# A change to a kernel

A Trainium2 kernel in raw Bass. Each change is traced through the code before it is run; then its result is given, and at the end why.

## The inputs

From the reference program:

~~~python
kernel_name = 'mk_adj_ffn_d1_adj_r2_70d53b'
~~~

The reference program's inputs, by name, type and shape:

~~~text
x: float32 [16, 512, 128]
adj: float32 [16, 512, 512]
L0_gnn_w_se: float32 [3, 128]
L0_gnn_b_se: float32 [3]
L0_gnn_conv1_w: float32 [128, 128, 1]
L0_gnn_bn1_g: float32 [128]
L0_gnn_bn1_b: float32 [128]
L0_gnn_bn1_m: float32 [128]
L0_gnn_bn1_v: float32 [128]
L0_gnn_conv2_w: float32 [128, 128, 17]
L0_gnn_bn2_g: float32 [128]
L0_gnn_bn2_b: float32 [128]
L0_gnn_bn2_m: float32 [128]
L0_gnn_bn2_v: float32 [128]
L0_gnn_w_msg: float32 [128, 128]
L0_gnn_b_msg: float32 [128]
L0_gnn_w_ih: float32 [384, 256]
L0_gnn_b_ih: float32 [384]
L0_gnn_w_hh: float32 [384, 128]
L0_gnn_b_hh: float32 [384]
L0_ffn_gamma: float32 [128]
L0_ffn_beta: float32 [128]
L0_ffn_Wr: float32 [128, 8]
L0_ffn_br: float32 [8]
L0_ffn_W1: float32 [8, 128, 256]
L0_ffn_b1: float32 [8, 256]
L0_ffn_W2: float32 [8, 256, 128]
L0_ffn_b2: float32 [8, 128]
~~~

## The kernel

This version passes the check below. Parts that the changes do not touch are left out, as marked.

~~~python
from contextlib import ExitStack
import numpy as np
import concourse.bass as bass
from concourse import mybir
F32 = mybir.dt.float32
F32R = mybir.dt.float32r
U32 = mybir.dt.uint32
I32 = mybir.dt.int32
ALU = mybir.AluOpType
ACT = mybir.ActivationFunctionType
AX = mybir.AxisListType
P = 128
GRAPHS = 16
NODES = 512
NT = NODES // P
# ... lines 16 to 20 left out
EXPERTS = 8
HALVES = 2
TOP = 2
EPS = 1e-5
TILE = 256
# ... lines 26 to 29 left out
DENSE = 2
ROUTED = GRAPHS - DENSE
TILES = ROUTED * NODES * TOP // TILE + EXPERTS - 1
STREAMED = SLOTS * (GRAPHS - FIRST)
LAST = TILES - STREAMED
# ... lines 35 to 43 left out
ROW = 144
R_W = P
R_ID = P + EXPERTS
DUMMY = EXPERTS * REGION
SE, CONV1, MSG = 0, 1, 2
CONV_A = 3
# ... lines 50 to 60 left out
HALF = NODES // 2
# ... lines 62 to 81 left out
X_OH = X_B2 + 1
XCOLS = X_B1 + 16
# ... lines 84 to 93 stand in the diff
TAB_FIRST = FIRST - 3
TAB_STEPS = 16
LAST_STEPS = 19
def constants():
    c = np.zeros((P, CCOLS), np.float32)
    c[:, C_ID:C_ID + P] = np.eye(P)
    c[:, C_TRI:C_TRI + P] = np.triu(np.ones((P, P)), 1)
# ... lines 101 to 105 left out
    c[:, C_IOTA:C_IOTA + EXPERTS] = np.arange(EXPERTS)
    c[:, C_IOTA + EXPERTS] = EXPERTS
    c[:, C_BASE:C_BASE + EXPERTS] = np.arange(EXPERTS) * REGION
    c[:, C_START:C_START + EXPERTS] = np.arange(EXPERTS) * REGION // P
    c[:, C_TID:C_TID + NT] = np.arange(P)[:, None] + P * np.arange(NT) - NODES
    c[:, C_STEP:C_STEP + LAST] = np.arange(LAST) * TILE
    c[:, C_TRI8:C_TRI8 + 64] = np.tril(np.ones((8, 8))).reshape(-1)
    c[:, C_OH:C_OH + 64] = np.eye(8).reshape(-1)
    return c
def pad_rows():
# ... lines 116 to 122 stand in the diff
    with ExitStack() as ctx:
        def sb(name, shape, dt=F32):
            return ctx.enter_context(nc.sbuf_tensor(name, shape, dt))
        def bank(name):
            return ctx.enter_context(nc.psum_tensor(name, [P, 512], F32))
        def sem(name):
# ... lines 129 to 147 left out
        xd_h = [sb(f"xd_h{i}", [P, NODES], F32R) for i in range(DENSE)]
        xd_l = [sb(f"xd_l{i}", [P, NODES], F32R) for i in range(DENSE)]
# ... lines 150 to 154 left out
        cst = sb("cst", [P, CCOLS])
        tri_r = sb("tri_r", [P, P], F32R)
# ... lines 157 to 165 stand in the diff
        ve = sb("ve", [P, 2 * NT])
        spare = sb("spare", [P, 2])
        rs = sb("rs", [P, 2 * NT])
# ... lines 169 to 172 left out
        xlT = sb("xlT", [P, NODES])
        xlT_h = sb("xlT_h", [P, NODES], F32R)
        xlT_l = sb("xlT_l", [P, NODES], F32R)
# ... lines 176 to 179 left out
        u_s = sb("u_s", [P, NODES], F32R)
        v_s = sb("v_s", [P, NODES], F32R)
        msg_t = sb("msg_t", [P, NT, P])
        ex = sb("ex", [P, NT, NODES])
        s_f, msg_f = (ex[:, j, :] for j in range(1, 3))
        xc_h = sb("xc_h", [P, NODES], F32R)
        xc_l = sb("xc_l", [P, NODES], F32R)
        nm_h, nm_l = (tile[:, :, :].rearrange("p h m -> p (h m)")[:, 0:NODES] for tile in (cv_h, cv_l))
        tr = sb("tr", [P, NODES])
        tz = sb("tz", [P, NODES])
        both = tz[:, 0:HALF]
# ... lines 191 to 202 stand in the diff
        pick = sb("pick", [P, NT, 2])
        gap = sb("gap", [P, NT])
# ... lines 205 to 245 left out
        G0, G1, G2, H0, H1, Y, C2, M = (bank(n) for n in ("G0", "G1", "G2", "H0", "H1", "Y", "C2", "M"))
        DIST = (G2, G1, G0, M)
        LOGITS, RANKS, COUNTS = C2[:, 0:32], C2[:, 32:64], C2[:, 64:64 + EXPERTS]
        XT, HID, YO = (H1, G2), (H0, G0), (Y, G1)
        w_loaded, w_hi_done, w_lo_done = (
            {name: sem(f"{what}_{name}") for name in parts} for what in ("w_loaded", "w_hi", "w_lo"))
        vec_loaded, ident_loaded, cst_loaded = sem("vec_loaded"), sem("ident_loaded"), sem("cst_loaded")
        conv_summed = sem("conv_summed")
        zeroed, rows_set, ones_set, half_set = sem("zeroed"), sem("rows_set"), sem("ones_set"), sem("half_set")
        dv_step, dv_pow = sem("dv_step"), sem("dv_pow")
        w1_loaded, w2_loaded, w1_hi, w12_ready, w12_stored = map(
            sem, ("w1_loaded", "w2_loaded", "w1_hi", "w12_ready", "w12_stored"))
        beta_set, pe_br, br_set, pe_b1, b1_set = map(sem, ("beta_set", "pe_br", "br_set", "pe_b1", "b1_set"))
        pads_stored, add_begun = sem("pads_stored"), sem("add_begun")
        x_ln_loaded, x_res_loaded, adj_loaded, out_set = map(
            sem, ("x_ln_loaded", "x_res_loaded", "adj_loaded", "out_set"))
        rows_out = [sem(f"rows_out{i}") for i in range(2)]
        pe_xnT, pe_xT, pe_conv1, pe_s, pe_msg, pe_router, pe_dist, pe_rank, pe_conv2, pe_msgT = map(
            sem, ("pe_xnT", "pe_xT", "pe_conv1", "pe_s", "pe_msg", "pe_router", "pe_dist", "pe_rank",
                  "pe_conv2", "pe_msgT"))
        pe_conv_s = sem("pe_conv_s")
        pe_nmp, pe_r, pe_z, pe_hn, pe_n, pe_outT = map(sem, ("pe_nmp", "pe_r", "pe_z", "pe_hn", "pe_n", "pe_outT"))
        xnT_f32, xlT_f32, h1_f32, s_f32, msg_f32, msg_done, gap_tanh, uv_hi, exp_done = map(
            sem, ("xnT_f32", "xlT_f32", "h1_f32", "s_f32", "msg_f32", "msg_done", "gap_tanh", "uv_hi", "exp_done"))
        both_f32, xc_hi, nmp_hi, r_tanh, z_tanh, gh_f32, n_tanh = map(
            sem, ("both_f32", "xc_hi", "nmp_hi", "r_tanh", "z_tanh", "gh_f32", "n_tanh"))
        ln1_step, xl_ready, ln2_step, nb_done, xn_ready, x1_ready, rstd = map(
            sem, ("ln1_step", "xl_ready", "ln2_step", "nb_done", "xn_ready", "x1_ready", "rstd"))
        xlT_hi, xlT_split, odd_hi, odd_split = map(sem, ("xlT_hi", "xlT_split", "odd_hi", "odd_split"))
        rt_step, uv_split, a_prod, xc_pre, xc_split = map(
# ... lines 276 to 281 stand in the diff
        xt_in = [sem(f"xt_in{i}") for i in range(RING)]
        w_in = [sem(f"w_in{i}") for i in range(RING)]
        pe_xtT, xT_hi, xT_split, pe_h, gelu_done, pe_y, yT_done, pe_yT, own_step, own_done, y_done, added = map(
            sem, ("pe_xtT", "xT_hi", "xT_split", "pe_h", "gelu_done", "pe_y", "yT_done", "pe_yT", "own_step",
# ... lines 286 to 292 left out
        def flat(tile):
            return tile[:, :, :].rearrange("p t d -> p (t d)")
# ... lines 295 to 297 left out
        def x1_of(d):
            return x1 if d < ROUTED else x1_d[d - ROUTED]
# ... lines 300 to 333 left out
        def _(sp):
# ... lines 335 to 346 left out
            sp.dma_start(x_ln[:], x_v[1]).then_inc(x_ln_loaded, 16)
            sp.dma_start(w1_raw[:], weights[:, W1 * P:(W1 + 16) * P]).then_inc(w1_loaded, 16)
            sp.dma_start(w_s[:, :, X_W2:X_W2 + 2 * P].bitcast(F32),
                         weights[:, W2 * P:(W2 + 16) * P].rearrange("p (e h) -> p e h", e=EXPERTS)).then_inc(w2_loaded, 16)
            sp.dma_start(routed[DUMMY:DUMMY + TAKEN, :], pads[0:TAKEN, :]).then_inc(pads_stored, 16)
            sp.dma_start(out[TOKENS:TOKENS + TAKEN, :], pads[0:TAKEN, 0:P]).then_inc(out_set, 16)
            def tile_loads(j, at, e):
                sp.dma_start(xt[j][:], routed[bass.ds(at, TILE), :].rearrange("(t p) c -> p t c", p=P)).then_inc(
                    xt_in[j], 16)
                sp.dma_start(w_t[j][:].bitcast(F32), w_all[bass.ds(e, 1), :, :].rearrange("e p h -> p (e h)")).then_inc(
# ... lines 357 to 361 left out
            def dense_loads(k):
# ... lines 363 to 366 left out
                sp.dma_start(wd[k % DENSE_BUFFERS][:].bitcast(F32), w_all[e, :, :]).then_inc(
                    wd_in[k % DENSE_BUFFERS], 16)
            def iteration(g, tail, more, moe):
# ... lines 370 to 375 left out
                if g == 1:
# ... lines 377 to 383 stand in the diff
                    if moe:
                        batch_load(g, 3)
                    if d < ROUTED:
                        sp.dma_start(out_v[d], x1[:]).then_inc(out_set, 16)
                if g < GRAPHS - 2:
                    sp.wait_ge(xl_ready, g + 2)
                    sp.dma_start(x_ln[:], x_v[g + 2]).then_inc(x_ln_loaded, 16)
                if more:
                    sp.wait_ge(a_prod, NT * g + NT)
# ... lines 393 to 399 stand in the diff
                if FIRST - 1 <= g < GRAPHS - 1:
# ... lines 401 to 405 left out
                if g == FIRST + 1:
                    sp.dma_start(routed[DUMMY + TAKEN:, :], pads[TAKEN:, :]).then_inc(pads_stored, 16)
                    sp.dma_start(out[TOKENS + TAKEN:, :], pads[TAKEN:, 0:P]).then_inc(pads_stored, 16)
# ... lines 409 to 412 left out
            sp.wait_ge(tab_step, TAB_STEPS * (ROUTED - 1 - TAB_FIRST) + LAST_STEPS)
            for e in range(EXPERTS):
                at = sp.value_load(t_pad[0:1, e:e + 1], min_val=e * REGION, max_val=e * REGION + TOKENS)
                sp.dma_start(routed[bass.ds(at, TILE), :], pads[0:TILE, :]).then_inc(pads_stored, 16)
            for i in range(2):
                sp.wait_ge(rows_out[i], 16 * NT * TOP * ((ROUTED + 1 - i) // 2))
# ... lines 419 to 441 left out
        def _(pe):
# ... lines 443 to 447 left out
            def transposes(psum, tile):
                for t in range(NT):
                    last = pe.transpose(psum[:, t * P:(t + 1) * P], tile[:, t * P:(t + 1) * P], ident)
                return last
            def row_transposes(psum, tile, blocks):
                for t in range(blocks):
                    last = pe.transpose(psum[:, t * P:(t + 1) * P], tile[:, t, 0:P], ident)
                return last
            def conv_sum(a, b):
                for i in range(a, b):
                    w = CONV_S + i if i < TAPS_B else CONV_A + i
                    last = product(C2[:, 0:HALF], w, cv_h[:, 2, i:i + HALF], cv_l[:, 2, i:i + HALF],
# ... lines 460 to 462 left out
            def conv_diff(a, b):
                for k in range(a, b):
                    h, i = divmod(k, TAPS_A)
                    last = product(C2[:, h * HALF:(h + 1) * HALF], CONV_A + k, cv_h[:, h, i:i + HALF],
# ... lines 467 to 476 left out
            def hidden_products(psum, w, x_h, x_l):
                for h in range(HALVES):
# ... lines 479 to 481 left out
                    last = pe.matmul(half, w[:, (2 + h) * P:(3 + h) * P], x_h, start=False, stop=True)
# ... lines 483 to 496 left out
            def second(m, w):
# ... lines 498 to 500 left out
                for h in range(HALVES):
                    last = pe.matmul(YO[bank_set(m)][:, 0:TILE], w[:, X_W2 + h * P:X_W2 + (h + 1) * P].bitcast(F32),
                                     ge[m % 2][:, h, :], start=(h == 0), stop=(h == HALVES - 1))
                last.then_inc(pe_y, 1)
            def back(m):
                pe.wait_ge(yT_done, m + 1)
                for t in range(TT):
                    last = pe.transpose(YO[bank_set(m)][:, TILE + t * P:TILE + (t + 1) * P],
                                        yT[m % 2][:, t * P:(t + 1) * P], ident)
                last.then_inc(pe_yT, 1)
            def first(g):
# ... lines 512 to 514 left out
                product(G0[:], CONV1, xlT_h[:], xlT_l[:]).then_inc(pe_conv1, 1)
# ... lines 516 to 522 left out
            def iteration(g, tail, more, moe):
# ... lines 524 to 530 left out
                        back(tile_of(g, j)[0] - 1)
                def tile_b(j):
# ... lines 533 to 538 stand in the diff
                                         start=True, stop=True)
                    last.then_inc(pe_b1, 1)
# ... lines 541 to 544 left out
                pe.wait_ge(odd_split, g + 1)
                if tail:
# ... lines 547 to 554 stand in the diff
                pe.wait_ge(xlT_f32, g + 1)
                transposes(M, msg_f).then_inc(pe_msgT, 1)
# ... lines 557 to 565 left out
                pe.wait_ge(uv_split, g + 1)
                dist(0)
                dist(1)
                if tail:
                    pe.wait_ge(x1_ready, d + 1)
                dist(2)
                pe.wait_ge(msg_done, g + 1)
                dist(3)
                tile_a(1)
# ... lines 575 to 581 stand in the diff
                if is_graph(g, 0):
                    pe.wait_ge(w_lo_done["gates"], 1)
# ... lines 584 to 601 stand in the diff
                for j in range(NT):
                    pe.wait_ge(a_prod, NT * g + j + 1)
                    last = pe.matmul(G0[:], msg_t[:, j, :], ex[:, j, :], start=(j == 0), stop=(j == NT - 1))
                last.then_inc(pe_nmp, 1)
# ... lines 606 to 609 left out
                if tail and d < ROUTED:
                    pe.wait_ge(rt_step, router_first(d) + ROUTER_PRE)
                    pe.matmul(COUNTS, ones_r[:], pre[:, NT, :], start=True, stop=True)
# ... lines 613 to 623 left out
                if tail:
                    pe.wait_ge(rt_step, router_first(d) + (ROUTER_STEPS - 2 if d < ROUTED else 1))
# ... lines 626 to 630 left out
            def idle(count):
                for _ in range(count):
                    pe.matmul(Y[:], ones_r[:], xc_h[:], start=True, stop=True)
            pe.wait_ge(ones_set, 1)
            idle(IDLE_TURN)
# ... lines 636 to 641 stand in the diff
            idle(IDLE_FIRST)
            pe.wait_ge(w_lo_done["first"], 1)
# ... lines 644 to 651 left out
            for i in range(-2, len(items) + 1):
# ... lines 653 to 664 left out
                    back(items[i - 1][0])
                if 0 <= i < len(items):
# ... lines 667 to 681 stand in the diff
        def _(act):
            def w_hi_part(name):
# ... lines 684 to 688 left out
                nc.scalar.copy(w_hi[:, first * P:(first + blocks) * P], raw).then_inc(w_hi_done[name], 1)
            def turned(n, s=0, before=None):
                act.wait_ge(pe_xtT, n + 1)
                if n >= 2:
                    act.wait_ge(pe_h, n - 1 if before is None else before + 1)
                nc.scalar.copy(xT_h[n % 2][:], XT[s][:, 0:TILE]).then_inc(xT_hi, 1)
            def gelu(m, w):
# ... lines 696 to 698 left out
                for h in range(HALVES):
                    last = nc.scalar.activation(ge[m % 2][:, h, :], HID[bank_set(m)][:, h * TILE:(h + 1) * TILE], ACT.Gelu,
                                                bias=w[:, X_B1 + h:X_B1 + h + 1].bitcast(F32))
                last.then_inc(gelu_done, 1)
# ... lines 703 to 708 left out
            def normalized_rows(d):
# ... lines 710 to 713 left out
                    act.wait_ge(zeroed, 3)
                for t in range(NT):
# ... lines 716 to 721 stand in the diff
            def turned_hi(graph):
                act.wait_ge(pe_xT, graph + 1)
                nc.scalar.copy(xlT_h[:], M[:]).then_inc(xlT_hi, 1)
            def first(g):
# ... lines 726 to 728 left out
                nc.scalar.activation(h1[:, PAD:PAD + NODES], G0[:], ACT.Relu, scale=dv[:, D_SC1:D_SC1 + 1],
                                     bias=dv[:, D_BI1:D_BI1 + 1]).then_inc(h1_f32, 1)
            def iteration(g, tail, more, moe):
# ... lines 732 to 750 left out
                nc.scalar.copy(u_s[0:96, :], s_f[0:96, :])
                nc.scalar.copy(v_s[0:64, :], s_f[0:64, :])
                nc.scalar.copy(v_s[96:P, :], s_f[96:P, :]).then_inc(uv_hi, 1)
                tile_gelu(0)
                tile_turned(1)
                act.wait_ge(pe_msg, g + 1)
# ... lines 757 to 769 stand in the diff
                act.wait_ge(pe_msgT, g + 1)
                nc.scalar.copy(flat(msg_t), M[:]).then_inc(msg_done, 1)
# ... lines 772 to 778 left out
                tile_gelu(1)
                tile_turned(2)
# ... lines 781 to 788 stand in the diff
                                     bias=dv[:, D_N:D_N + 1]).then_inc(gh_f32, 1)
# ... lines 790 to 796 left out
                nc.scalar.copy(nm_h, G0[:]).then_inc(nmp_hi, 1)
                tile_results(2)
                if tail:
# ... lines 800 to 824 left out
            for i in range(-2, len(items)):
# ... lines 826 to 835 left out
                        gelu(item[0], wd[item[4] % DENSE_BUFFERS])
# ... lines 837 to 846 stand in the diff
                    gap_weights(d)
        @block.gpsimd
        def _(pool):
# ... lines 850 to 915 left out
            pool.wait_ge(out_set, 16 * (ROUTED + 1))
# ... lines 917 to 921 left out
        def _(dve):
            def w_lo_part(name):
# ... lines 924 to 926 left out
                nc.vector.tensor_tensor(w_lo[:, cols], raw, w_hi[:, cols].bitcast(F32),
                                        ALU.subtract).then_inc(w_lo_done[name], 1)
            def split(src, dst_h, dst_l, hi_done, lo_done, g):
                nc.vector.tensor_copy(dst_h, src).then_inc(hi_done, 1)
                dve.wait_ge(hi_done, g + 1)
                nc.vector.tensor_tensor(dst_l, src, dst_h.bitcast(F32), ALU.subtract).then_inc(lo_done, 1)
            def stack(tile, src, pattern, a=0, b=P):
                return nc.vector.scalar_tensor_tensor(out=tile[a:b, :], in0=tile[a:b, :].bitcast(F32),
                                                      scalar=cst[a:b, pattern:pattern + 1], in1=src[a:b, :],
                                                      op0=ALU.mult, op1=ALU.add)
            def over(ap, axis, shape):
                return ap.unsqueeze(axis).broadcast_to(shape)
            def small_tables():
# ... lines 940 to 943 left out
                dve.wait_ge(pe_br, 1)
# ... lines 945 to 950 stand in the diff
                for t in range(NT):
                    last = nc.vector.bn_stats(st[:, which, t, :], src[:, t, :])
                last.then_inc(step, 1)
                dve.wait_ge(step, 3 * g + 1)
                carry_wait()
                for t in range(NT):
                    last = nc.vector.bn_aggr(mv[:, which, t, :], st[:, which, t, :])
                last.then_inc(step, 1)
                dve.wait_ge(step, 3 * g + 2)
                nc.vector.tensor_scalar(ve[:, which * NT:(which + 1) * NT], mv[:, which, :, 1], scale, bias, ALU.mult,
                                        ALU.add).then_inc(step, 1)
            def roots(g, a, b):
                first = (2 + 3 * ROOT_STEPS) * g
                root, square, half = rs[:, a:b], rt_t[:, a:b], rt_h[:, a:b]
                if a == 0:
                    dve.wait_ge(ln2_step, 3 * g)
# ... lines 967 to 970 left out
                nc.vector.tensor_scalar(half, ve[:, a:b], -0.5, None, ALU.mult).then_inc(root_step, 1)
                for i in range(ROOT_STEPS):
# ... lines 973 to 975 left out
                    nc.vector.tensor_tensor(square, root, root, ALU.mult).then_inc(root_step, 1)
                    yield
                    dve.wait_ge(root_step, done + 1)
                    nc.vector.tensor_tensor(square, square, half, ALU.mult).then_inc(root_step, 1)
                    yield
                    dve.wait_ge(root_step, done + 2)
                    nc.vector.scalar_tensor_tensor(out=root, in0=square, scalar=1.5, in1=root, op0=ALU.add,
                                                   op1=ALU.mult).then_inc(root_step, 1)
# ... lines 984 to 991 left out
            def normalize_x(graph):
                if graph == 0:
                    dve.wait_ge(rstd, 1)
                for t in range(NT):
                    last = nc.vector.tensor_scalar(xl[:, t, :], x_ln[:, t, :], mv[:, 1, t, 0:1],
                                                   rs[:, NT + t:NT + t + 1], ALU.subtract, ALU.mult)
                last.then_inc(xl_ready, 1)
            def split_lo(graph):
                dve.wait_ge(xlT_hi, graph + 1)
                nc.vector.tensor_tensor(xlT_l[:], M[:], xlT_h[:].bitcast(F32), ALU.subtract).then_inc(xlT_split, 1)
            def router_steps(d):
                done = [0]
                def step(instruction, wait=True):
                    done[0] += 1
                    instruction.then_inc(rt_step, 1)
                    if wait:
# ... lines 1008 to 1015 stand in the diff
                    step(last)
                    step(nc.vector.tensor_tensor(gap[:], top[:, :, 0], top[:, :, 1], ALU.subtract), wait=False)
                    assert done[0] == ROUTER_GAP
                    for t in range(NT):
                        last = nc.vector.max_index(top_i[:, t, :], top[:, t, :], lg[:, t, :])
                    step(last)
# ... lines 1022 to 1024 left out
                    step(nc.vector.tensor_tensor(hots, over(cst[:, C_IOTA:C_IOTA + EXPERTS], 1, [P, NT * 2, EXPERTS]),
                                                 over(picks, 2, [P, NT * 2, EXPERTS]), ALU.is_equal))
# ... lines 1027 to 1071 left out
                def step(instruction, wait=True, beside=None):
                    done[0] += 1
                    instruction.then_inc(tab_step, 1)
                    if wait:
                        if beside:
                            next(beside, None)
                        dve.wait_ge(tab_step, first + done[0])
# ... lines 1079 to 1128 left out
            def tile_lo(n, s=0):
                dve.wait_ge(xT_hi, n + 1)
                nc.vector.tensor_tensor(xT_l[n % 2][:], XT[s][:, 0:TILE], xT_h[n % 2][:].bitcast(F32),
                                        ALU.subtract).then_inc(xT_split, 1)
            def own_weight(n, j, loads):
                dve.wait_ge(w_in[j], loads)
                dve.wait_ge(xt_in[j], loads)
                nc.vector.tensor_tensor(pick_w[n % 4][:], xt[j][:, :, R_W:R_W + EXPERTS],
                                        over(w_t[j][:, X_OH:X_OH + EXPERTS].bitcast(F32), 1, [P, TT, EXPERTS]),
                                        ALU.mult).then_inc(own_step, 1)
# ... lines 1139 to 1143 left out
            def weigh(n, m=None):
# ... lines 1145 to 1148 left out
                nc.vector.tensor_tensor(y, YO[bank_set(m)][:, TILE:2 * TILE].rearrange("p (t d) -> p t d", t=TT),
                                        over(own_w[n % 4][:], 2, [P, TT, P]), ALU.mult).then_inc(y_done, 1)
            def dense_weigh(m, q, e, u, k, before):
                if before is None:
                    dve.wait_ge(xn_ready, ROUTED + q + 1)
                    dve.wait_ge(rt_step, router_first(ROUTED + q + 1))
# ... lines 1155 to 1157 left out
                for i in range(TT):
                    t = u * TT + i
                    last = nc.vector.scalar_tensor_tensor(
                        out=x1_d[q][:, t, :], in0=YO[bank_set(m)][:, TILE + i * P:TILE + (i + 1) * P],
# ... lines 1162 to 1180 stand in the diff
                nc.vector.scalar_tensor_tensor(out=nb[:], in0=mv[:, 0, :, 0], scalar=-1.0, in1=rs[:, 0:NT],
                                               op0=ALU.mult, op1=ALU.mult).then_inc(nb_done, 1)
            def first(g):
                dve.wait_ge(h1_f32, g + 1)
                split(h1[:, 1:PADDED:2], cv_h[:, 2, :], cv_l[:, 2, :], odd_hi, odd_split, g)
            def differences(g):
                nc.vector.tensor_tensor(diff[:, 0, :], h1[:, 0:PADDED:2], h1[:, 1:PADDED:2], ALU.subtract)
                nc.vector.tensor_tensor(diff[:, 1, :], h1[:, 2:PADDED + 2:2], h1[:, 1:PADDED:2],
                                    ALU.subtract).then_inc(diff_f32, 1)
                dve.wait_ge(diff_f32, g + 1)
                split(diff[:], cv_h[:, 0:2, :], cv_l[:, 0:2, :], diff_hi, diff_split, g)
            def iteration(g, tail, more, moe):
# ... lines 1193 to 1197 left out
                if is_graph(g, 1):
                    dve.wait_ge(w1_hi, 1)
                    nc.vector.scalar_tensor_tensor(
                        out=w_s[:, :, 2 * P:4 * P], in0=w1_raw[:].rearrange("p (e h) -> p e h", e=EXPERTS),
                        scalar=vec[:, V_GAMMA:V_GAMMA + 1], in1=w_s[:, :, 0:2 * P].bitcast(F32), op0=ALU.mult,
                        op1=ALU.subtract).then_inc(w12_ready, 1)
# ... lines 1204 to 1227 left out
                if is_graph(g, 0):
                    statistics_x(1)
# ... lines 1230 to 1236 stand in the diff
                    table_of(d - 1)[1](of_rows)
                    for _ in of_rows:
                        pass
                else:
                    all_roots(g, 0 if tail else NT, 2 * NT if more else NT)
                if tail:
# ... lines 1243 to 1247 left out
                for j in range(NT):
                    dve.wait_ge(exp_done, NT * g + j + 1)
                    nc.vector.tensor_tensor(ex[:, j, :], ex[:, j, :], adj[:, j, :], ALU.mult).then_inc(a_prod, 1)
                tile_split(2)
                tile_own(1)
# ... lines 1253 to 1259 stand in the diff
                dve.wait_ge(pe_conv2, g + 1)
                dve.wait_ge(xc_base, g + 1)
                nc.vector.scalar_tensor_tensor(out=pairs, in0=C2[:].rearrange("p (h m) -> p m h", h=2),
                                               scalar=dv[:, D_SC2:D_SC2 + 1], in1=pairs, op0=ALU.mult,
# ... lines 1264 to 1270 left out
                nc.vector.scalar_tensor_tensor(out=xc_l[:], in0=xc[:], scalar=0.0, in1=xc_h[:].bitcast(F32),
                                               op0=ALU.max, op1=ALU.subtract).then_inc(xc_split, 1)
                if tail:
                    choose()
                    if d >= ROUTED:
                        dense_split(d - ROUTED)
                dve.wait_ge(nmp_hi, g + 1)
                nc.vector.tensor_tensor(nm_l, G0[:], nm_h.bitcast(F32), ALU.subtract).then_inc(nmp_split, 1)
                tile_split(3)
                tile_own(2)
                if tail:
                    place()
                    if TAB_FIRST <= d < ROUTED:
                        count()
                dve.wait_ge(r_tanh, g + 1)
                dve.wait_ge(gh_f32, g + 1)
# ... lines 1287 to 1299 stand in the diff
                tile_split(4)
                tile_own(3)
# ... lines 1302 to 1309 stand in the diff
            nc.vector.memset(ones_r[:].bitcast(F32), 1.0)
# ... lines 1311 to 1316 left out
            nc.vector.tensor_scalar(dv[:, D_P1:D_P2 + 1], vec[:, V_V1:V_V2 + 1], EPS, None, ALU.add).then_inc(dv_step, 1)
# ... lines 1318 to 1321 left out
            nc.vector.tensor_scalar(wr_g[:], vec[:, V_WR:V_WR + EXPERTS], vec[:, V_GAMMA:V_GAMMA + 1], None,
                                    ALU.mult).then_inc(beta_set, 1)
            nc.vector.tensor_scalar(dv[:, D_N:D_N + 1], vec[:, V_HH + 2:V_HH + 3], 0.5, None,
                                    ALU.mult).then_inc(dv_step, 1)
# ... lines 1326 to 1330 left out
            nc.vector.tensor_tensor(dv[:, D_SC1:D_SC2 + 1], vec[:, V_G1:V_G2 + 1], dv[:, D_P1:D_P2 + 1],
                                    ALU.mult).then_inc(dv_step, 1)
            dve.wait_ge(dv_step, 4)
            nc.vector.tensor_tensor(dv[:, D_BI1:D_BI2 + 1], vec[:, V_M1:V_M2 + 1], dv[:, D_SC1:D_SC2 + 1],
                                    ALU.mult).then_inc(dv_step, 1)
            dve.wait_ge(dv_step, 5)
            nc.vector.tensor_tensor(dv[:, D_BI1:D_BI2 + 1], vec[:, V_B1:V_B2 + 1], dv[:, D_BI1:D_BI2 + 1],
                                    ALU.subtract).then_inc(dv_step, 1)
# ... lines 1339 to 1354 left out
            for i in range(-2, len(items) + 1):
# ... lines 1356 to 1360 left out
                if i >= 1:
# ... lines 1362 to 1364 left out
                    else:
                        half = (item[1], item[3])
# ... lines 1367 to 1373 stand in the diff
                        next(of_rows)
                if i == AT_SUM + 3:
# ... lines 1376 to 1378 left out
                if i == AT_NORM + 1:
                    dense_split(DENSE - 1)
                if i == AT_ROUTE + 1:
                    choose(M[:, 0:NT * EXPERTS])
                if i == AT_ROUTE + 2:
                    place()
def kernel(**inputs):
# ... lines 1386 to 1425 left out
    v[:, V_WR:V_WR + EXPERTS] = e["Wr"]
# ... lines 1427 to 1432 stand in the diff
        "consts": constants(),
        "pads": pad_rows(),
# ... lines 1435 to 1437 left out
    routed = nc.dram_tensor("routed", (DUMMY + LAST * TILE, ROW), F32, kind="Internal").ap()
    w_all = nc.dram_tensor("w_all", (EXPERTS, P, XCOLS), F32, kind="Internal").ap()
    out = nc.dram_tensor("out", (TOKENS + LAST * TILE, P), F32, kind="ExternalOutput").ap()
    gnn_moe(nc, *args, routed, w_all, out)
    result = run_bass_kernel_spmd(nc, [arrays], core_ids=[0])
    return result.results[0]["out"][0:TOKENS].reshape(a["x"].shape)
~~~

## The check

Each version is built for the chip and then run in the instruction-level simulator with its race detector on. The run must end, and the outputs must be finite and agree with the reference within bounds. A version can fail by a data race, a semaphore race, a deadlock, NaN or inf, wrong values, a read of memory that it has not written, or a refusal by the build. The simulator fills memory that was never written with NaN and refuses most reads of bytes that still belong to an earlier tile.

## Change 1, to the kernel above

~~~diff
--- before.py
+++ after.py
@@ -84,10 +84,10 @@
 DENSE_BUFFERS = 3
 ROOT_STEPS = 3
 ROOT_MAGIC = 0x5F3759DF
-ROUTER_GAP = 3
-ROUTER_PRE = 12
-ROUTER_STEPS = 20
-DENSE_STEPS = 9
+ROUTER_GAP = 4
+ROUTER_PRE = 13
+ROUTER_STEPS = 21
+DENSE_STEPS = 10
 AT_SUM, AT_ROWS, AT_NORM, AT_ROUTE = 2, 7, 9, 11
 ROOT_PART = 5
 IDLE_TURN, IDLE_FIRST, IDLE_CONV = 13, 4, 10
@@ -116,7 +116,7 @@
     r = np.zeros((LAST * TILE, ROW), np.float32)
     r[:, R_ID] = (TOKENS + np.arange(LAST * TILE)).astype(np.uint32).view(np.float32)
     return r
-def gnn_moe(nc, x, adj_t, weights, vectors, consts, pads, routed, w_all, out):
+def gnn_moe(nc, x, x_t, adj_t, weights, vectors, consts, pads, routed, w_all, out):
     x_v = x.rearrange("g (t p) d -> g p t d", p=P)
     adj_v = adj_t.rearrange("g (t p) n -> g p t n", p=P)
     out_v = out[0:TOKENS, :].rearrange("(g t p) d -> g p t d", p=P, t=NT)
@@ -157,9 +157,10 @@
         ones_r = sb("ones_r", [P, P], F32R)
         minus_half = sb("minus_half", [P, NT])
         wr_g = sb("wr_g", [P, EXPERTS])
+        wr_c = sb("wr_c", [P, EXPERTS])
         br_b = sb("br_b", [P, EXPERTS])
         x_ln = sb("x_ln", [P, NT, P])
-        x_res = sb("x_res", [P, NT, P])
+        x_res = sb("x_res", [P, NODES])
         adj = sb("adj", [P, NT, NODES])
         st = sb("st", [P, 2, NT, 6])
         mv = sb("mv", [P, 2, NT, 2])
@@ -191,12 +192,14 @@
         gh = sb("gh", [P, NODES])
         gr = sb("gr", [P, NODES])
         nn = sb("nn", [P, NODES])
+        x1T = sb("x1T", [P, NODES])
         xc = nn
         x1 = sb("x1", [P, NT, P])
         x1_d = [sb(f"x1_d{i}", [P, NT, P]) for i in range(DENSE - 1)] + [x1]
         w_d = [sb(f"w_d{i}", [P, NT, EXPERTS]) for i in range(DENSE)]
         rows = [sb(f"row{i}", [P, NT, ROW]) for i in range(2)]
         xnT = sb("xnT", [P, NODES])
+        lg_s = sb("lg_s", [P, NT, EXPERTS])
         lg = sb("lg", [P, NT, EXPERTS])
         top = sb("top", [P, NT, 8])
         top_i = sb("top_i", [P, NT, 8], U32)
@@ -276,6 +279,7 @@
             sem, ("rt_step", "uv_split", "a_prod", "xc_pre", "xc_split"))
         diff_f32, diff_hi, diff_split = map(sem, ("diff_f32", "diff_hi", "diff_split"))
         nmp_split, gate_step, gru_step, xc_base = map(sem, ("nmp_split", "gate_step", "gru_step", "xc_base"))
+        x1T_half, x1T_ready, wr_summed, wr_set = map(sem, ("x1T_half", "x1T_ready", "wr_summed", "wr_set"))
         root_step = sem("root_step")
         tab_step, xd_hi, xd_split = map(sem, ("tab_step", "xd_hi", "xd_split"))
         wd_in = [sem(f"wd_in{i}") for i in range(DENSE_BUFFERS)]
@@ -377,7 +381,7 @@
                     sp.wait_ge(w12_ready, 2)
                     sp.dma_start(w_all.rearrange("e p h -> p e h"), w_s[:].bitcast(F32)).then_inc(w12_stored, 16)
                 if moe:
-                    sp.wait_ge(gru_step, 3 * d + 3)
+                    sp.wait_ge(x1T_ready, d + 1)
                     batch_load(g, 2)
                 if tail:
                     sp.wait_ge(x1_ready, d + 1)
@@ -393,7 +397,7 @@
                     sp.dma_start(adj[:], adj_v[g + 1]).then_inc(adj_loaded, 16)
                 if FIRST - 1 <= g < GRAPHS - 1:
                     sp.wait_ge(tab_step, TAB_STEPS * (g - 1 - TAB_FIRST))
-                sp.dma_start(x_res[:], x_v[g]).then_inc(x_res_loaded, 16)
+                sp.dma_start(x_res[:], x_t[g]).then_inc(x_res_loaded, 16)
                 if g == FIRST - 1:
                     sp.wait_ge(w12_stored, 16)
                     sp.wait_ge(pads_stored, 16)
@@ -533,6 +537,7 @@
                     if moe:
                         second(tile_of(g, j)[0], w_t[tile_of(g, j)[1]])
                 if is_graph(g, 1):
+                    pe.wait_ge(wr_set, 1)
                     pe.wait_ge(w1_loaded, 16)
                     for n in range(16):
                         last = pe.matmul(H0[:, n:n + 1], w1_raw[:, n * P:(n + 1) * P], vec[:, V_BETA:V_BETA + 1],
@@ -547,8 +552,8 @@
                     pe.wait_ge(gate_step, 2 * d + 2)
                 conv_sum(0, 5)
                 if tail:
-                    pe.wait_ge(gru_step, 3 * d + 3)
-                    transposes(G0, gr).then_inc(pe_outT, 1)
+                    pe.wait_ge(x1T_ready, d + 1)
+                    transposes(G0, x1T).then_inc(pe_outT, 1)
                 conv_sum(5, TAPS_A)
                 tile_b(0)
                 pe.wait_ge(msg_f32, g + 1)
@@ -575,7 +580,7 @@
                 conv_diff(4, 14)
                 tile_b(1)
                 conv_diff(14, TAPS)
-                if tail:
+                if tail and d >= ROUTED:
                     pe.wait_ge(xn_ready, d + 1)
                     pe.wait_ge(exp_done, NT * g + 3)
                     row_transposes(G0, rows[d % 2], NT).then_inc(pe_xnT, 1)
@@ -584,18 +589,18 @@
                 pe.wait_ge(exp_done, NT * g + NT)
                 product(G1[:], HH + 1, xlT_h[:], xlT_l[:], stop=False)
                 product(G2[:], HH, xlT_h[:], xlT_l[:], stop=False)
-                if tail:
-                    pe.wait_ge(xnT_f32, d + 1)
+                if tail and d >= ROUTED:
+                    pe.wait_ge(xnT_f32, d - ROUTED + 1)
                 product(G0[:], HH + 2, xlT_h[:], xlT_l[:]).then_inc(pe_hn, 1)
                 if more:
                     pe.wait_ge(xl_ready, g + 2)
                     transposes(M, flat(xl)).then_inc(pe_xT, 1)
                 tile_a(2)
                 if tail:
-                    pe.wait_ge(xnT_f32, d + 1)
+                    pe.wait_ge(x1T_ready, d + 1)
                     pe.wait_ge(xc_pre, g + 1)
                     for t in range(NT):
-                        last = pe.matmul(LOGITS[:, t * EXPERTS:(t + 1) * EXPERTS], xnT[:, t * P:(t + 1) * P], wr_g[:],
+                        last = pe.matmul(LOGITS[:, t * EXPERTS:(t + 1) * EXPERTS], x1T[:, t * P:(t + 1) * P], wr_c[:],
                                          start=True, stop=True)
                     last.then_inc(pe_router, 1)
                 pe.wait_ge(gh_f32, g + 1)
@@ -636,6 +641,7 @@
             pe.wait_ge(beta_set, 2)
             pe.matmul(H0[:, 16:16 + EXPERTS], beta_b[:], vec[:, V_WR:V_WR + EXPERTS], start=True,
                       stop=True).then_inc(pe_br, 1)
+            pe.matmul(H0[:, 32:32 + EXPERTS], ones_r[:].bitcast(F32), wr_g[:], start=True, stop=True).then_inc(wr_summed, 1)
             pe.wait_ge(ident_loaded, 16)
             pe.wait_ge(xl_ready, 1)
             transposes(M, flat(xl)).then_inc(pe_xT, 1)
@@ -667,15 +673,15 @@
                     item = items[i]
                     second(item[0], w_t[item[2]] if is_tile(item) else wd[item[4] % DENSE_BUFFERS])
                 if i == AT_SUM:
-                    pe.wait_ge(gru_step, 3 * g + 3)
-                    transposes(M, gr).then_inc(pe_outT, 1)
+                    pe.wait_ge(x1T_ready, g + 1)
+                    transposes(M, x1T).then_inc(pe_outT, 1)
                 if i == AT_NORM:
                     pe.wait_ge(xn_ready, g + 1)
                     row_transposes(C2, rows[g % 2], NT).then_inc(pe_xnT, 1)
                 if i == AT_ROUTE:
-                    pe.wait_ge(xnT_f32, g + 1)
+                    pe.wait_ge(x1_ready, g + 1)
                     for t in range(NT):
-                        last = pe.matmul(M[:, t * EXPERTS:(t + 1) * EXPERTS], xnT[:, t * P:(t + 1) * P], wr_g[:],
+                        last = pe.matmul(M[:, t * EXPERTS:(t + 1) * EXPERTS], x1T[:, t * P:(t + 1) * P], wr_c[:],
                                          start=True, stop=True)
                     last.then_inc(pe_router, 1)
         @block.scalar
@@ -716,6 +722,11 @@
                     last = nc.scalar.activation(rows[d % 2][:, t, 0:P], x1_of(d)[:, t, :], ACT.Identity, scale=rs[:, t:t + 1],
                                                 bias=nb[:, t:t + 1])
                 last.then_inc(xn_ready, 1)
+            def states(d, out_t):
+                act.wait_ge(pe_outT, d + 1)
+                if x1_of(d) is x1:
+                    act.wait_ge(out_set, 16 * min(d, ROUTED) + 16)
+                nc.scalar.copy(flat(x1_of(d)), out_t[:]).then_inc(x1_ready, 1)
             def gap_weights(d):
                 act.wait_ge(rt_step, router_first(d) + ROUTER_GAP)
                 nc.scalar.activation(gap_t[:], gap[:], ACT.Tanh, scale=0.5).then_inc(gap_tanh, 1)
@@ -757,13 +768,15 @@
                 nc.scalar.activation(msg_f, G1[:], ACT.Relu, bias=vec[:, V_BM:V_BM + 1]).then_inc(msg_f32, 1)
                 act.wait_ge(xlT_split, g + 1)
                 if tail:
-                    act.wait_ge(gru_step, 3 * d + 1)
+                    act.wait_ge(gru_step, 2 * d + 1)
                 nc.scalar.copy(xlT[:], M[:]).then_inc(xlT_f32, 1)
+                if tail:
+                    states(d, G0)
                 if is_graph(g, 0):
                     w_hi_part("gates")
                 act.wait_ge(pe_conv_s, g + 1)
                 if tail:
-                    act.wait_ge(gru_step, 3 * d + 3)
+                    act.wait_ge(x1T_ready, d + 1)
                 nc.scalar.activation(both, C2[:, 0:HALF], ACT.Identity, scale=dv[:, D_SC2:D_SC2 + 1],
                                      bias=dv[:, D_BI2:D_BI2 + 1]).then_inc(both_f32, 1)
                 tile_results(0)
@@ -781,8 +794,8 @@
                 if tail:
                     normalized_rows(d)
                 tile_results(1)
-                if tail:
-                    act.wait_ge(pe_xnT, d + 1)
+                if tail and d >= ROUTED:
+                    act.wait_ge(pe_xnT, d - ROUTED + 1)
                     nc.scalar.copy(xnT[:], G0[:]).then_inc(xnT_f32, 1)
                 act.wait_ge(pe_hn, g + 1)
                 nc.scalar.activation(gh[:], G0[:], ACT.Identity, scale=0.5,
@@ -837,10 +850,12 @@
                 if i >= 0:
                     item = items[i]
                     results(item[0], w_t[item[2]] if is_tile(item) else wd[item[4] % DENSE_BUFFERS])
+                if i == AT_SUM:
+                    states(d, M)
                 if i == AT_ROWS:
                     normalized_rows(d)
                 if i == AT_NORM:
-                    act.wait_ge(pe_xnT, d + 1)
+                    act.wait_ge(pe_xnT, DENSE)
                     act.wait_ge(xd_split, DENSE - 1)
                     nc.scalar.copy(xnT[:], C2[:]).then_inc(xnT_f32, 1)
                 if i == AT_ROUTE + 1:
@@ -945,6 +960,9 @@
                 nc.vector.tensor_tensor(br_b[:], H0[:, 16:16 + EXPERTS], vec[:, V_BR:V_BR + EXPERTS],
                                         ALU.add).then_inc(br_set, 1)
                 dve.wait_ge(br_set, 1)
+                dve.wait_ge(wr_summed, 1)
+                nc.vector.scalar_tensor_tensor(out=wr_c[:], in0=H0[:, 32:32 + EXPERTS], scalar=-1.0 / P, in1=wr_g[:],
+                                               op0=ALU.mult, op1=ALU.add).then_inc(wr_set, 1)
             def carry_wait():
                 nc.vector.memset(spare[:], 0.0)
             def statistics(src, which, step, g, scale, bias):
@@ -1008,8 +1026,9 @@
                         dve.wait_ge(rt_step, router_first(d) + done[0])
                 def choose(logits=LOGITS):
                     dve.wait_ge(pe_router, d + 1)
-                    step(nc.vector.tensor_tensor(lg[:], logits.rearrange("p (t e) -> p t e", t=NT),
-                                                 over(br_b[:], 1, [P, NT, EXPERTS]), ALU.add))
+                    step(nc.vector.tensor_tensor(lg_s[:], logits.rearrange("p (t e) -> p t e", t=NT),
+                                                 over(rs[:, 0:NT], 2, [P, NT, EXPERTS]), ALU.mult))
+                    step(nc.vector.tensor_tensor(lg[:], lg_s[:], over(br_b[:], 1, [P, NT, EXPERTS]), ALU.add))
                     carry_wait()
                     for t in range(NT):
                         last = nc.vector.max(top[:, t, :], lg[:, t, :])
@@ -1162,19 +1181,11 @@
                         scalar=w_d[q][:, t, e:e + 1], in1=x1_d[q][:, t, :], op0=ALU.mult, op1=ALU.add)
                 last.then_inc(y_done, 1)
             def dense_split(q):
-                dve.wait_ge(xnT_f32, ROUTED + q + 1)
+                dve.wait_ge(xnT_f32, q + 1)
                 nc.vector.tensor_copy(xd_h[q][:], xnT[:]).then_inc(xd_hi, 1)
                 dve.wait_ge(xd_hi, q + 1)
                 nc.vector.tensor_tensor(xd_l[q][:], xnT[:], xd_h[q][:].bitcast(F32), ALU.subtract).then_inc(xd_split, 1)
-            def residual_sum(d, out_t):
-                dve.wait_ge(pe_outT, d + 1)
-                dve.wait_ge(x_res_loaded, 16 * d + 16)
-                if x1_of(d) is x1:
-                    dve.wait_ge(out_set, 16 * min(d, ROUTED) + 16)
-                if d > 0:
-                    dve.wait_ge(xn_ready, d)
-                nc.vector.scalar_tensor_tensor(out=flat(x1_of(d)), in0=out_t[:], scalar=0.5, in1=flat(x_res), op0=ALU.mult,
-                                               op1=ALU.add).then_inc(x1_ready, 1)
+            def state_statistics(d):
                 dve.wait_ge(x1_ready, d + 1)
                 statistics(x1_of(d), 0, ln2_step, d, 1.0 + EPS, EPS * EPS)
             def shift(d):
@@ -1230,7 +1241,7 @@
                     w_lo_part("gates")
                     small_tables()
                 if tail:
-                    residual_sum(d, G0)
+                    state_statistics(d)
                 tile_own(0)
                 if TAB_FIRST < d <= ROUTED:
                     of_rows = roots(g, 0, 2 * NT if more else NT)
@@ -1253,7 +1264,7 @@
                 dve.wait_ge(both_f32, g + 1)
                 dve.wait_ge(xlT_f32, g + 1)
                 if tail:
-                    dve.wait_ge(gru_step, 3 * d + 3)
+                    dve.wait_ge(x1T_ready, d + 1)
                 pairs = xc[:].rearrange("p (m h) -> p m h", h=2)
                 nc.vector.tensor_tensor(pairs, xlT[:].rearrange("p (m h) -> p m h", h=2),
                                         both.unsqueeze(2).broadcast_to([P, HALF, 2]), ALU.add).then_inc(xc_base, 1)
@@ -1287,13 +1298,15 @@
                 nc.vector.scalar_tensor_tensor(out=tr[:], in0=tr[:], scalar=1.0, in1=gh[:], op0=ALU.add,
                                                op1=ALU.mult).then_inc(gate_step, 1)
                 dve.wait_ge(z_tanh, g + 1)
-                if tail:
-                    dve.wait_ge(pe_outT, d + 1)
                 nc.vector.scalar_tensor_tensor(out=gr[:], in0=tz[:], scalar=1.0, in1=xlT[:], op0=ALU.add,
                                                op1=ALU.mult).then_inc(gru_step, 1)
                 if more:
                     first(g + 1)
                 tile_weigh(2)
+                dve.wait_ge(gru_step, 2 * g + 1)
+                dve.wait_ge(x_res_loaded, 16 * g + 16)
+                nc.vector.scalar_tensor_tensor(out=gr[:], in0=gr[:], scalar=0.5, in1=x_res[:], op0=ALU.mult,
+                                               op1=ALU.add).then_inc(x1T_half, 1)
                 dve.wait_ge(pe_n, g + 1)
                 dve.wait_ge(gate_step, 2 * g + 1)
                 nc.vector.tensor_tensor(tr[:], tr[:], C2[:], ALU.add).then_inc(gate_step, 1)
@@ -1302,8 +1315,12 @@
                 dve.wait_ge(n_tanh, g + 1)
                 nc.vector.scalar_tensor_tensor(out=tz[:], in0=tz[:], scalar=-1.0, in1=nn[:], op0=ALU.add,
                                                op1=ALU.mult).then_inc(gru_step, 1)
-                dve.wait_ge(gru_step, 3 * g + 2)
-                nc.vector.tensor_tensor(gr[:], gr[:], tz[:], ALU.subtract).then_inc(gru_step, 1)
+                if tail:
+                    dve.wait_ge(pe_router, d + 1)
+                dve.wait_ge(gru_step, 2 * g + 2)
+                dve.wait_ge(x1T_half, g + 1)
+                nc.vector.scalar_tensor_tensor(out=x1T[:], in0=tz[:], scalar=-0.5, in1=gr[:], op0=ALU.mult,
+                                               op1=ALU.add).then_inc(x1T_ready, 1)
                 tile_weigh(3)
                 if more:
                     differences(g + 1)
@@ -1367,7 +1384,7 @@
                         dense_weigh(*item, sums.get(half))
                         sums[half] = item[0]
                 if i == AT_SUM + 1:
-                    residual_sum(d, M)
+                    state_statistics(d)
                 if i == AT_SUM + 2:
                     of_rows = roots(GRAPHS, 0, NT)
                     for _ in range(ROOT_PART):
@@ -1427,6 +1444,7 @@
     v[:, V_EB2:V_EB2 + EXPERTS] = e["b2"].T
     arrays = {
         "x": np.ascontiguousarray(a["x"]),
+        "x_t": np.ascontiguousarray(a["x"].transpose(0, 2, 1)),
         "adj_t": np.ascontiguousarray(a["adj"].transpose(0, 2, 1)),
         "weights": w,
         "vectors": v,
~~~

### Trace

1. Hunks in order.
 - Constants: ROUTER_GAP 4, ROUTER_PRE 13, ROUTER_STEPS 21, DENSE_STEPS 10.
 - `gnn_moe` and `arrays` gain `x_t`, second in both. Its shape is [16, 128, 512].
 - SBUF: `wr_c` (32 B per partition), `x1T` (2048 B), `lg_s` (128 B). `x_res` keeps its bytes.
 - Semaphores `x1T_half, x1T_ready, wr_summed, wr_set`.
 - SP: batch gate becomes `x1T_ready`; `x_res` loads `x_t[g]`.
 - PE: `wr_set` wait at graph 1; G0 and M transposes take `x1T`; `pe_xnT` only for d >= 14; router uses `x1T` and `wr_c`; one extra matmul into H0[:, 32:40].
 - ACT: `states(d)` copies G0 or M to x1.
 - DVE: `wr_c`, the extra router step, `state_statistics`, the residual folded into the GRU, and a lost `xn_ready` wait.

2. Algebra. Old: 0.5*(gr - tz) + x. New: `gr` = 0.5*gr + x_res, then `x1T` = -0.5*tz + gr. These are equal. `x_t` is x transposed to (g, d, n), so `x_t[g]` is [128, 512] with columns in node order t*128+p, the order the block transposes give. Router: xn·wr_g = rs*(x1·wr_g - mean*sum(wr_g)) = rs * x1·(wr_g - sum/128). `scalar=-1.0 / P` with `ones_r` as stationary gives that sum on every partition. The identity holds.

3. Router step counts. Steps are mult 1, add 2, max 3, subtract 4, which matches `assert done[0] == ROUTER_GAP`. The PE wait for dense graphs at `router_first(d) + 1` frees C2; step 1 is still the instruction that reads LOGITS. The mult has one PSUM input and one SBUF input broadcast to [P, NT, EXPERTS], which is legal for VectorE. `step` waits before `lg_s` is read.

4. H0 bank. Could the new matmul write H0[:, 32:40] while DVE reads H0[:, 16:24]? The Trainium skill's PSUM page makes the hazard per bank and quadrant, so disjoint columns do not help, and `pe_br` fires one matmul earlier. The read is in `small_tables`, called inside DVE `iteration(0)`. `first(0)`, whose printed body waits `h1_f32` 1, must come before that iteration, because iterations only call `first(g + 1)`. `h1_f32` comes from ACT after `pe_conv1`, a PE product issued after the `transposes(M, flat(xl))` that follows the new matmul. Matmuls complete in program order by the TensorE page, so that chain separates the two. On the other side, `pe.wait_ge(wr_set, 1)` precedes the graph 1 writes to H0, and it also covers the first router read of `wr_c`. `wr_g` is covered by `pe.wait_ge(beta_set, 2)`.

5. DVE now waits `x_res_loaded` 16*g+16 in iteration g. Can SP be stuck before that load? Its printed waits are `xl_ready` g+2, `a_prod` 4g+4 and `tab_step` 16*(g-1-TAB_FIRST).
 - g=0: `a_prod` 4 is earlier in DVE's body. `xl_ready` 2 must also be earlier, since `first(g + 1)` needs the transposed xl of graph 1.
 - g=FIRST-1: 16 steps, the table of FIRST-3, finished early in that same iteration by `table_of(d - 1)[1](of_rows)`.
 - g=14: tables up to 12, also finished.
 - g=15: no `a_prod` or `tab_step` wait.
 The waits inside `batch_load` are left out. The load cannot overwrite live data: SP has passed `x1_ready` d+1, which follows `x1T_ready` d+1 and hence the read of the old `x_res`.

6. `x1T` reuse. It is written at the end of iteration g. The previous value's readers are the transposes and the router matmul; `dve.wait_ge(pe_router, d + 1)` precedes the write, and the router follows the transposes on PE. `gr` no longer has a PE reader, so the lost `pe_outT` wait guarded nothing else there. `gru_step` is now 2 per graph: ACT's xlT overwrite waits 2*d+1, after `gr` read xlT. The in-place `gr` waits 2*g+1; the last op waits 2*g+2 and `x1T_half` g+1.

7. G0. Transposes into it wait `x1T_ready` d+1, which DVE reached after `first(g)` saw `h1_f32`, so ACT's read of G0 has ended. The next writer is `dist(2)`, after `pe.wait_ge(x1_ready, d + 1)`, now posted by ACT after its copy. `product(G0, HH + 2)` has `exp_done` NT*g+NT, so the missing `xnT` wait for d < 14 leaves no open reader.

8. Removed `dve.wait_ge(xn_ready, d)`. It kept DVE from rewriting `rs` and `nb` while ACT's `normalized_rows(d-1)` read them. Is it replaced? `state_statistics` waits `x1_ready` d+1. That increment sits on an ACT copy queued after `normalized_rows(d-1)`, and the ACT queue is strict FIFO. The rewrites by `roots` and `nb` come after that wait. x1's old readers are ACT's `normalized_rows` (it precedes `xc_hi` d+1, which DVE waits for before it posts `x1T_ready` d+1, and `pe_outT` d+1 follows that), the out DMA (`out_set` 16*min(d,14)+16, moved to ACT) and the earlier bn_stats, which precedes `x1T_ready` d+1 on DVE with `ln2_step` waits.

9. Does ACT waiting `pe_outT` in `states` form a ring? PE issues those transposes before `pe.wait_ge(msg_f32, g + 1)`, and ACT posts `msg_f32` before `states`. No cycle results. In the tail at i=2, ACT runs `results` and then `states`; PE issues `second(item)` and then the transposes. DVE takes statistics at i=3, after both.

10. xnT counts. d=14 gives `pe_xnT` 1 and `xnT_f32` 1; d=15 gives 2. Waits are 1, then DENSE = 2; `dense_split(q)` waits q+1, and `xd_split` 1 guards the second xnT copy. M at AT_ROUTE is rewritten after `x1_ready` 16, when ACT has left it.

11. `choose` reads `rs[:, 0:NT]` after `roots` of the same iteration, and `step` waits for that read before the next `roots`. `tz` and `nn` are reused only after `x1T_ready` d+1 on ACT and DVE. SBUF grows by 2208 B; the total cannot be formed from the printed lines.

12. Forecast: no fault is found. The riskiest new access is the H0[:, 32:40] matmul beside DVE's H0 read, closed by `dve.wait_ge(h1_f32, g + 1)` in `first(0)`. Next is the `rs`/`nb` rewrite, closed by `dve.wait_ge(x1_ready, d + 1)`. Remaining doubt lies in left-out waits and the space total. The version should pass.

Verdict before the run: it passes the check (chance of passing: 82 in 100).

### Result

The version passed the check. It also gave the right result on a Trainium2 chip.

## Why change 1 passed

A near version failed with a data race:

~~~text
PsumBankConflict: PSUM bank conflict (core 0): Activation READ(G0) and the earlier DVE READ(G0) both use PSUM bank 0, partitions 0-31, and nothing orders them: the earlier instruction is DVE instruction #119 and engine Activation is only synchronized with DVE instructions through #103.
Prior Instruction I-9838 : DVE BNStats out=[dt.float32@st_set+18:[[48, 128], [1, 6]]] in=[dt.float32@G0_set+384:[[512, 128], [1, 128]]]  update:S[ln2_step]++1
Current Instruction I-6840 : ACT TensorCopy wait:S[out_set]>=16 out=[dt.float32@x1_set:[[512, 128], [1, 512]]] in=[dt.float32@G0_set:[[512, 128], [1, 512]]]  update:S[x1_ready]++1
~~~

From that version to this one:

~~~diff
--- before.py
+++ after.py
@@ -574,5 +574,4 @@
                 if tail:
                     pe.wait_ge(x1_ready, d + 1)
-                    pe.wait_ge(ln2_step, 3 * d + 1)
                 dist(2)
                 pe.wait_ge(msg_done, g + 1)
@@ -682,5 +681,4 @@
                 if i == AT_ROUTE:
                     pe.wait_ge(x1_ready, g + 1)
-                    pe.wait_ge(ln2_step, 3 * g + 1)
                     for t in range(NT):
                         last = pe.matmul(M[:, t * EXPERTS:(t + 1) * EXPERTS], x1T[:, t * P:(t + 1) * P], wr_c[:],
@@ -1188,7 +1186,7 @@
                 dve.wait_ge(xd_hi, q + 1)
                 nc.vector.tensor_tensor(xd_l[q][:], xnT[:], xd_h[q][:].bitcast(F32), ALU.subtract).then_inc(xd_split, 1)
-            def state_statistics(d, out_t):
-                dve.wait_ge(pe_outT, d + 1)
-                statistics(out_t[:].rearrange("p (t d) -> p t d", t=NT), 0, ln2_step, d, 1.0 + EPS, EPS * EPS)
+            def state_statistics(d):
+                dve.wait_ge(x1_ready, d + 1)
+                statistics(x1_of(d), 0, ln2_step, d, 1.0 + EPS, EPS * EPS)
             def shift(d):
                 nc.vector.scalar_tensor_tensor(out=nb[:], in0=mv[:, 0, :, 0], scalar=-1.0, in1=rs[:, 0:NT],
@@ -1244,5 +1242,5 @@
                     small_tables()
                 if tail:
-                    state_statistics(d, G0)
+                    state_statistics(d)
                 tile_own(0)
                 if TAB_FIRST < d <= ROUTED:
@@ -1387,5 +1385,5 @@
                         sums[half] = item[0]
                 if i == AT_SUM + 1:
-                    state_statistics(d, M)
+                    state_statistics(d)
                 if i == AT_SUM + 2:
                     of_rows = roots(GRAPHS, 0, NT)
~~~

The easiest place to break was the bank holding the transposed state: G0 in the loop, M at the end. It must be evacuated to x1 and also feed the LayerNorm statistics.

Here ACT is its only reader, through `nc.scalar.copy(flat(x1_of(d)), out_t[:]).then_inc(x1_ready, 1)`. DVE takes statistics from the SBUF copy: `dve.wait_ge(x1_ready, d + 1)`, then `statistics(x1_of(d), 0, ln2_step, ...)`. G0 is next overwritten by `dist(2)`, behind `pe.wait_ge(x1_ready, d + 1)`.

The near version passed `out_t` to `statistics`, so bn_stats read G0 after `dve.wait_ge(pe_outT, d + 1)`. ACT's copy waited for the same `pe_outT`. Both engines could then read the bank together. The message names that pair: DVE BNStats I-9838 on G0_set+384 (block t=3), and ACT TensorCopy I-6840, which waits `out_set` 16 (d=0). ACT was ordered with DVE only through #103, while the earlier read is #119. The message does not name the M call.

The deciding rule stands in both the message and the Trainium skill's PSUM page: two engines' accesses to one bank and quadrant need ordering, read against read included. On a chip the near version is not run.

The trace in hindsight. Step 8 came nearest. It quotes the `x1_ready` wait in `state_statistics`, but uses it for `rs` and `nb`, not for the G0 bank.

Step 7 follows G0's writers and ACT's copy, yet never asks whether DVE reads G0 beside that copy. Step 12 ranks H0[:, 32:40] as riskiest; the near run shows G0 was the more fragile place. The H0 chain in step 4 does hold.

Step 5's list of SP's printed waits before the load is incomplete: it leaves out `w12_ready` 2 at g=1, `x1T_ready` d+1 and `x1_ready` d+1, though the same step uses the last one further on. No step's conclusion is false. The recounts agree: 32 + 2048 + 128 = 2208 B, and `gru_step` rises 2 per graph.

Step 4's order of `first(0)` is inferred, since that call is left out; step 5 leaves `batch_load` unseen. The pass settles the space doubt and finds no deadlock in that run.

To carry over. When a PSUM evacuation moves to another engine, list every engine that reads that bank and find the wait ordering each pair, reads against reads included. Statistics taken from the SBUF copy behind the copy's semaphore avoid the pair.
